# A change to a kernel

A Trainium2 kernel in raw Bass. Each change is traced through the code before it is run; then its result is given, and at the end why.

## The inputs

The reference program's inputs, by name, type and shape:

~~~text
x: float32 [128, 64, 384]
adj: float32 [128, 64, 64]
L0_gnn_W_left: float32 [2, 384, 384]
L0_gnn_W_right: float32 [2, 384, 384]
L0_gnn_W_lin: float32 [2, 384, 384]
L0_gnn_b_lin: float32 [2, 384]
L0_gnn_ln_a: float32 [2, 384]
L0_gnn_ln_b: float32 [2, 384]
L1_gnn_Wl: float32 [2, 384, 384]
L1_gnn_bl: float32 [2, 384]
L1_gnn_Ws: float32 [2, 384, 384]
L1_gnn_bs: float32 [2, 384]
L1_gnn_Wr: float32 [2, 384, 384]
L1_gnn_br: float32 [2, 384]
L1_gnn_ln_w: float32 [2, 384]
L1_gnn_ln_b: float32 [2, 384]
~~~

## The kernel

This version passes the check below. Parts that the changes do not touch are left out, as marked.

~~~python
from contextlib import ExitStack
import numpy as np
import concourse.bass as bass
from concourse import mybir
ALU = mybir.AluOpType
ACT = mybir.ActivationFunctionType
AX = mybir.AxisListType
F32 = mybir.dt.float32
F32R = mybir.dt.float32r
BF16 = mybir.dt.bfloat16
P = 128
NT = 4
TOK = NT * P
STREAMS = 2
# ... lines 15 to 20 stand in the diff
    c = np.zeros((P, C_ALL), np.float32)
    j, i = np.arange(P)[:, None], np.arange(P)[None, :]
# ... lines 23 to 27 left out
def nth(i, unit, per, k):
    return i * (UNITS * per) + (unit * per + k + 1)
# ... lines 30 to 33 left out
class Shared:
    def __init__(self, nc, ctx, H, layers):
        self.H = H
        self.KO = KO = H // P
        self.HC = H + 2
        def sb(name, shape, dt=F32):
            return ctx.enter_context(nc.sbuf_tensor("b_" + name, shape, dt))
        self.const = sb("const", [P, C_ALL])
# ... lines 42 to 47 stand in the diff
        self.bias = sb("bias", [P, 3, layers, H])
        self.gain_f = sb("gain_f", [P, KO])
# ... lines 50 to 54 left out
        self.turn = [ctx.enter_context(nc.psum_tensor(f"b_turn{n}", [P, 512], F32)) for n in range(2)]
        self.work = [ctx.enter_context(nc.psum_tensor(f"b_work{n}", [P, 512], F32)) for n in range(RING)]
        self.score_ps = ctx.enter_context(nc.psum_tensor("b_score_ps", [P, NT, 2, P], F32))
        self.stored = [ctx.enter_context(nc.semaphore(f"b_stored{s}")) for s in range(STREAMS)]
        self.turned, self.turn_read, self.ht_ready, self.score_full = (
            ctx.enter_context(nc.semaphore("b_" + n)) for n in ("turned", "turn_read", "ht_ready", "score_full"))
        self.eye_ready, self.part_set = (ctx.enter_context(nc.semaphore("b_" + n)) for n in ("eye_ready", "part_set"))
        self.folded, self.next_split, self.next_small, self.bank_free = (
# ... lines 63 to 68 stand in the diff
    ht, score_ps = sh.ht[s], sh.score_ps
    for t in range(NT):
        tile = slice(t * P, (t + 1) * P)
        for k in range(sh.KO):
            mm = pe.matmul(score_ps[:, t, :, :], ht[:, k, 0, tile], ht[:, k, :, tile],
                           start=(t % 2 == 0 and k == 0), stop=False, skip_group_check=True)
    mm.then_inc(sh.score_full, 1)
def gated_layers(nc, ctx, sh, x, x_t, adj, adj_t, w_left, w_right, w_lin_t, b_lin, ln_a, ln_b, table, x1,
                 next_w, next_b, next_ln_w, next_ln_b):
    H, KO, HC = sh.H, sh.KO, sh.HC
    const, w_hi, w_lo, x_in, a_tr = sh.const, sh.w_hi, sh.w_lo, sh.x_in, sh.a_tr
    z, turn, score_ps, stored = sh.z, sh.turn, sh.score_ps, sh.stored
    ht_hi, ht_lo = ([h[:, :, half, :] for h in sh.ht] for half in range(2))
    LAYERS = w_left.shape[0]
    B = x.shape[0]
    PASSES = B * x.shape[1] // (TOK * STREAMS)
    SCALE = float(H) ** -0.5
    EPS = 1e-3
    QB, VB = 2 * KO, NT
    WN = QB + 2 * NT
    assert LAYERS == 2 and WN * UNITS % RING == 0 and UNITS * KO % 2 == 0
# ... lines 90 to 95 stand in the diff
        def late(name, shape, dt=F32):
            return ctx.enter_context(nc.sbuf_tensor("g_" + name, shape, dt))
        def sb(name, shape, dt=F32):
            return overlaid.enter_context(nc.sbuf_tensor("g_" + name, shape, dt))
        def sem(name):
            return ctx.enter_context(nc.semaphore("g_" + name))
# ... lines 102 to 116 left out
        foffset = [late(f"foffset{s}", [P, NT]) for s in range(STREAMS)]
        fvar = late("fvar", [P, NT])
        frstd = [late(f"frstd{s}", [P, NT]) for s in range(STREAMS)]
        next_stage = [sb(f"next_stage{n}", [P, KO, H]) for n in range(2)]
        ht_full = sb("ht_full", [P, KO, TOK])
        bias = sb("bias", [P, LAYERS, H])
        x_res = [sb("x_res0", [P, NT, H]), x_res1]
# ... lines 124 to 134 left out
        eye = const[:, C_EYE:C_EYE + P]
# ... lines 136 to 147 left out
        next_stage_in = [sem(f"next_stage_in{n}") for n in range(3)]
        x_split = sem("x_split")
        next_upper, next_split, next_small = sem("next_upper"), sh.next_split, sh.next_small
        x_loaded = [sem(f"x_loaded{s}") for s in range(STREAMS)]
# ... lines 152 to 155 left out
        turned, turn_read, ht_ready = sem("turned"), sem("turn_read"), sem("ht_ready")
# ... lines 157 to 162 left out
        denom_ready, rstd_ready, z_ready = sem("denom_ready"), sem("rstd_ready"), sem("z_ready")
        offset_ready, foffset_ready = sem("offset_ready"), sem("foffset_ready")
# ... lines 165 to 172 left out
        def layer_of(unit):
            return unit % UNITS // STREAMS
        def used(i, use):
            return i * (UNITS * WN) + (use + 1)
        def sync_program(sp):
# ... lines 178 to 207 left out
            def one_pass(i, last):
                for s in range(STREAMS):
                    wait(sp, summed, i * (STREAMS * NT) + (s + 1 - STREAMS) * NT)
                    sp.dma_start(x_res[s][:], x_v[i, s]).then_inc(res_loaded[s], 16)
                    sp.wait_ge(x_split, (i * STREAMS + s + 1) * KO)
                    if not last:
# ... lines 214 to 220 stand in the diff
                        load_adj(i + 1, s)
                    else:
# ... lines 223 to 227 left out
                        store_x1(i, s)
            def store_x1(i, s):
# ... lines 230 to 237 stand in the diff
                    sp.dma_start(a_tr[s][h, :, h], adj_t_v[0, s, b]).then_inc(sh.adj_loaded[s], 16)
            def next_tables():
# ... lines 240 to 254 left out
            def store_last(s):
                store_x1(PASSES - 1, s)
            return store_last
        def tensor_program(pe):
            def turn_block(i, unit, k):
# ... lines 260 to 262 left out
                bank = turn[(s * KO + k) % 2]
                for t in range(NT):
                    mm = pe.transpose(bank[:, t * P:(t + 1) * P], z[s][:, t, k * P:(k + 1) * P], eye)
# ... lines 266 to 280 left out
            def scores(i, unit, turn_next):
# ... lines 282 to 284 left out
                for t in range(NT):
# ... lines 286 to 289 left out
                    for n, (h, q) in enumerate(pairs):
                        mm = pe.matmul(score_ps[:, t, :, :], h, q, start=(n == 0), stop=(n == len(pairs) - 1))
                mm.then_inc(score_full, 1)
            def value(i, unit, t, uses=1):
                layer, s = divmod(unit % UNITS, STREAMS)
                pe.wait_ge((first_split, second_split)[layer], 3)
                bank = work_bank(i, value_use(unit, t))
                pairs = [(h[s][:, k, t * P:(t + 1) * P], w[:, layer, 2, k, :])
                         for k in range(KO) for h, w in three_products(ht_hi, ht_lo, w_hi, w_lo)]
                for n, (h, w) in enumerate(pairs):
                    mm = pe.matmul(bank[:, 0:H], h, w, start=(n == 0), stop=(n == len(pairs) - 1))
                mm.then_inc(work_full, uses)
            def contexts(i, unit):
                pe.wait_ge(prob_lo_ready, nth(i, unit, 1, 0))
                pe.wait_ge(ones_set, nth(i, unit, 1, 0))
                for t in range(NT):
                    pe.wait_ge(v_lo_ready, nth(i, unit, NT, t))
                    bank = work_bank(i, context_use(unit, t))
# ... lines 308 to 322 stand in the diff
                symmetric_scores(pe, sh, 0)
            def one_pass(i, last):
# ... lines 325 to 337 stand in the diff
                        next_scores()
                    contexts(i, unit)
                    if more:
                        for j in range(1, QB):
                            query(i, unit + 1, j).then_inc(work_full, 1)
                        value(i, unit + 1, 0)
                    if turn_next:
                        turn_block(i, unit + 2, 0)
                        turn_block(i, unit + 2, 1)
                    if more:
                        scores(i, unit + 1, turn_next)
            pe.wait_ge(const_in, 16)
            query(0, 0, 0).then_inc(work_full, 1 + NT)
            for j in range(1, QB):
# ... lines 352 to 354 left out
            with pe.Fori(0, PASSES - 1) as i:
                one_pass(i, False)
            one_pass(PASSES - 1, True)
        def scalar_program(act):
            def weight_hi(n):
# ... lines 360 to 366 stand in the diff
            def next_turn_out(k):
                act.wait_ge(sh.turned, k + 1)
                nc.scalar.activation(ht_hi[0][:, k, :], turn[k % 2][:], ACT.Copy).then_inc(sh.turn_read, 1)
            def turn_out(i, unit, k):
                layer, s = divmod(unit % UNITS, STREAMS)
                if layer == 0:
                    act.wait_ge(x_loaded[s], 16 * (i + unit // UNITS + 1))
                    nc.scalar.activation(ht_hi[s][:, k, :], xt_in[s][:, k, :], ACT.Copy).then_inc(turn_read, 1)
                else:
                    act.wait_ge(turned, (i * STREAMS + s) * KO + k + 1)
                    for out in (ht_full[:, k, :], ht_hi[s][:, k, :]):
                        op = nc.scalar.activation(out, turn[(s * KO + k) % 2][:], ACT.Relu,
                                                  bias=shift_f[:, k:k + 1], scale=gain_f[:, k:k + 1])
                    op.then_inc(turn_read, 1)
# ... lines 381 to 391 left out
            def value_hi(i, unit, t):
                act.wait_ge(work_free, used(i, value_use(unit, t)))
                nc.scalar.activation(v_hi[:, t, 0:H], v_full[:, t, :], ACT.Copy).then_inc(v_hi_ready, 1)
            def contexts_out(i, unit):
# ... lines 396 to 398 left out
                for t in range(NT):
                    use = context_use(unit, t)
                    act.wait_ge(work_full, used(i, use))
                    nc.scalar.activation(z[s][:, t, :], work[use % RING][:, 0:HC], ACT.Copy).then_inc(ctx_ready, 1)
            def final_normalise(i, s, tiles=NT):
                act.wait_ge(foffset_ready, i * STREAMS + s + 1)
                for t in range(tiles):
                    nc.scalar.activation(z[s][:, t, 0:H], z[s][:, t, 0:H], ACT.Identity, scale=frstd[s][:, t:t + 1],
                                         bias=foffset[s][:, t:t + 1]).then_inc(x1_ready, 1)
            def normalise(i, s):
                act.wait_ge(offset_ready, i * STREAMS + s + 1)
                for t in range(NT):
                    nc.scalar.activation(z[s][:, t, 0:H], z[s][:, t, 0:H], ACT.Identity, scale=rstd[:, t:t + 1],
                                         bias=offset[:, t:t + 1]).then_inc(z_ready, 1)
            def up_to_contexts(i, unit, last):
                more = not (last and unit == UNITS - 1)
                if more and layer_of(unit + 1) == 1:
                    for k in range(KO):
                        turn_out(i, unit + 1, k)
# ... lines 418 to 430 stand in the diff
                    contexts_out(i, unit)
            def one_pass(i, last):
# ... lines 433 to 559 left out
        def vector_program(dve):
            def weight_lo(n):
                dve.wait_ge(upper_split, n + 1)
                hi, lo = weight_halves[n]
                nc.vector.tensor_tensor(lo, stage[n], hi.bitcast(F32), ALU.subtract).then_inc(first_split, 1)
            def first_x_lo(k):
                dve.wait_ge(turn_read, k + 1)
                nc.vector.tensor_tensor(ht_lo[0][:, k, :], xt_in[0][:, k, :], ht_hi[0][:, k, :].bitcast(F32),
                                        ALU.subtract).then_inc(x_split, 1)
            def turn_lo(i, unit, k):
                s = unit - STREAMS
# ... lines 571 to 576 stand in the diff
                                        ALU.subtract).then_inc(sh.ht_ready, 1)
            def query_lo(i, unit, j):
                d, m = divmod(j, KO)
                dve.wait_ge(q_hi_ready, nth(i, unit, QB, j))
                bank = work[query_use(unit, j) % RING][:].rearrange("p (t i) -> p t i", t=NT)
                op = nc.vector.tensor_tensor(q_lo[:, m, :, d, :], bank, q_hi[:, m, :, d, :].bitcast(F32),
                                             ALU.subtract)
                op.then_inc(work_free, 1)
            def mask_scores(i, unit):
                s = unit % STREAMS
                dve.wait_ge(score_full, nth(i, unit, 1, 0))
                if unit % UNITS < STREAMS:
                    dve.wait_ge(keep_ready[s], i + unit // UNITS + 1)
                nc.vector.tensor_tensor(score_l[:], score_ps[:, :, 0, :], keep_l[s][:], ALU.mult)
                nc.vector.tensor_tensor(score_r[:], score_ps[:, :, 1, :], a_nat[s][:], ALU.mult).then_inc(masked, 1)
                dve.wait_ge(masked, nth(i, unit, 1, 0))
                nc.vector.tensor_tensor(score_l[:], score_l[:], score_r[:], ALU.add).then_inc(score_ready, 1)
# ... lines 594 to 640 left out
            def add_residual(i, s, tiles=range(NT)):
                dve.wait_ge(res_loaded[s], 16 * (i + 1))
                for t in tiles:
                    dve.wait_ge(scaled, i * (STREAMS * NT) + s * NT + t + 1)
                    nc.vector.scalar_tensor_tensor(z[s][:, t, 0:H], z[s][:, t, 0:H], 0.0, x_res[s][:, t, :],
                                                   ALU.max, ALU.add).then_inc(summed, 1)
# ... lines 647 to 649 left out
            def final_var(i, s):
# ... lines 651 to 656 left out
                nc.vector.tensor_tensor(fvar[:], fvar[:], fmv[:, :, 1], ALU.add).then_inc(fvar_ready, 1)
            def final_offset(i, s):
                dve.wait_ge(frstd_ready, i * STREAMS + s + 1)
                nc.vector.scalar_tensor_tensor(foffset[s][:], fmv[:, :, 0], -1.0, frstd[s][:], ALU.mult, ALU.mult)\
                    .then_inc(foffset_ready, 1)
            def one_pass(i, last):
                for unit in range(UNITS):
                    more = not (last and unit == UNITS - 1)
                    layer, s = divmod(unit, STREAMS)
                    if more:
                        variances(i, unit)
# ... lines 668 to 673 stand in the diff
                            gain_and_shift(i, s, 2)
                            gain_and_shift(i, s, 3)
                        up_to_contexts(i, unit + 1, last, s if layer == 1 else None)
            def up_to_contexts(i, unit, last, s):
                more = not (last and unit == UNITS - 1)
                turn_next = more and layer_of(unit + 1) == 1
                if turn_next:
                    turn_lo(i, unit + 1, 0)
# ... lines 682 to 702 stand in the diff
                if more:
                    query_lo(i, unit + 1, 0)
                context_stats(i, unit, 0, more)
                if s is not None:
                    final_stats(i, s, NT - 1)
                context_stats(i, unit, 1, more)
                if s is not None:
# ... lines 710 to 751 left out
def softmax_layers(nc, ctx, sh, gated, x1, adj_t, w_nbr_t, table, out):
    H, KO, HC = sh.H, sh.KO, sh.HC
    const, w_hi, w_lo, x_in, a_tr = sh.const, sh.w_hi, sh.w_lo, sh.x_in, sh.a_tr
    bias, gain_f, shift_f, gain, shift = sh.bias, sh.gain_f, sh.shift_f, sh.gain, sh.shift
    x_loaded, adj_loaded = sh.x_loaded, sh.adj_loaded
    ht, z, turn, score_ps, stored = sh.ht, sh.z, sh.turn, sh.score_ps, sh.stored
    ht_hi, ht_lo = ([h[:, :, half, :] for h in sh.ht] for half in range(2))
    turned, turn_read, ht_ready, score_full = sh.turned, sh.turn_read, sh.ht_ready, sh.score_full
    eye_r, part = sh.eye_r, sh.part
    LAYERS = w_nbr_t[0].shape[0]
    PASSES = x1.shape[0] // (TOK * STREAMS)
    SCALE = float(H) ** -0.5
    SIDES = 3
    VB = NT * SIDES
    WN = VB + NT
    LAST_GT = 1
# ... lines 768 to 773 stand in the diff
    with ExitStack() as block_ctx:
        def sb(name, shape, dt=F32):
            return ctx.enter_context(nc.sbuf_tensor("s_" + name, shape, dt))
        def sem(name):
            return ctx.enter_context(nc.semaphore("s_" + name))
        keep = [[sb(f"keep{s}{n}", [P, NT, P]) for n in range(3)] for s in range(STREAMS)]
        x_res = [sb(f"x_res{s}", [P, NT, H]) for s in range(STREAMS)]
# ... lines 781 to 799 left out
        foffset = [sb(f"foffset{s}", [P, NT]) for s in range(STREAMS)]
        fvar = sb("fvar", [P, NT])
        frstd = [sb(f"frstd{s}", [P, NT]) for s in range(STREAMS)]
        FIRST = 1
        work = sh.work[FIRST:] + sh.work[:FIRST]
# ... lines 805 to 810 stand in the diff
        upper_split, split = sem("upper_split"), sem("split")
        x_copied = [sem(f"x_copied{s}") for s in range(STREAMS)]
# ... lines 813 to 816 left out
        max_ready, bias_ready, sums_ready = sem("max_ready"), sem("bias_ready"), sem("sums_ready")
# ... lines 818 to 821 left out
        stats_ready, mean_ready, total_begun, total_ready, var_ready, rstd_ready, z_ready = (
            sem("stats_ready"), sem("mean_ready"), sem("total_begun"), sem("total_ready"), sem("var_ready"),
            sem("rstd_ready"), sem("z_ready"))
        offset_ready, foffset_ready = sem("offset_ready"), sem("foffset_ready")
        normed, gained, scaled, summed, fstats_ready = sem("normed"), sem("gained"), sem("scaled"), sem("summed"), sem("fstats_ready")
        fmean_ready, fvar_ready, frstd_ready, out_ready = sem("fmean_ready"), sem("fvar_ready"), sem("frstd_ready"), sem("out_ready")
# ... lines 828 to 830 left out
        before = [16 * (PASSES + 1) for _ in range(STREAMS)]
        def freed(i, unit, j):
            return nth(i, unit, WN, j) + RING
        def layer_of(unit):
            return unit % UNITS // STREAMS
        def in_layer(i, unit):
            return (i + unit // UNITS) * STREAMS + unit % STREAMS + 1
        stage = [b[:, 0:KO, 0:H] for b in (x_res[0], x_res[1], x_res[0])]
        block = block_ctx.enter_context(nc.Block())
        @block.sync
        def _(sp):
            store_last = gated_sync(sp)
# ... lines 843 to 849 stand in the diff
                    sp.dma_start(a_tr[s][h, :, h], adj_t_v[i, s, b]).then_inc(adj_loaded[s], 16)
            sp.wait_ge(folded, 1)
            load_weight(0)
            load_weight(1)
            store_last(0)
            sp.wait_ge(split, 1)
            load_weight(2)
            store_last(1)
# ... lines 858 to 869 stand in the diff
                        sp.wait_ge(keep_ready[s], i + 1)
                        load_adj(i + 1, s)
                    if last and s == STREAMS - 1:
                        half = NT // 2
                        sp.wait_ge(out_ready, i * (STREAMS * NT) + NT * s + half)
# ... lines 875 to 877 left out
                    else:
                        sp.wait_ge(out_ready, i * (STREAMS * NT) + NT * (s + 1))
                        sp.dma_start(out_v[i, s], z[s][:, :, 0:H]).then_inc(stored[s], 16)
            one_pass(0, False)
            with sp.Fori(1, PASSES - 1) as i:
                one_pass(i, False)
            one_pass(PASSES - 1, True)
            for s in range(STREAMS):
                sp.wait_ge(stored[s], before[s] + 16 * (PASSES + s))
        @block.tensor
# ... lines 888 to 906 stand in the diff
                return work[(unit * WN + j) % RING]
            def scores(i, unit):
                pe.wait_ge(ht_ready, nth(i, unit, KO, KO - 1))
                pe.wait_ge(sums_ready, nth(i, unit, 1, -1))
                symmetric_scores(pe, sh, unit % STREAMS)
            def fold_parts(i, unit):
                pe.wait_ge(part_copied, nth(i, unit, 1, 0))
                for bank in (0, 2):
                    pe.matmul(score_ps[:, bank:bank + 2, 0, :], eye_r[:], part[:, bank:bank + 2, :],
                              start=False, stop=False, skip_group_check=True)
                for t in range(NT):
                    mm = pe.matmul(score_ps[:, t, 0, :], part[:, t, :], eye_r[:], start=False,
                                   stop=(t == NT - 1), skip_group_check=True)
                mm.then_inc(folded, 1)
            def turn_exponentials(i, unit):
                pe.wait_ge(sums_ready, nth(i, unit, 1, 0))
                for t in range(NT):
                    mm = pe.transpose(turn[0][:, t * P:(t + 1) * P], expo[:, t, :], eye)
                mm.then_inc(exp_turned, 1)
            def values(i, unit, j):
# ... lines 927 to 930 left out
                if side < 2:
                    pe.wait_ge(seeded, nth(i, unit, 2 * NT, 2 * t + side))
                    bank = work[(unit * WN + j) % RING]
                else:
                    bank = work_bank(i, unit, j)
                pairs = [(h[s][:, k, t * P:(t + 1) * P], w[:, layer, side, k, :])
                         for k in range(KO) for h, w in three_products(ht_hi, ht_lo, w_hi, w_lo)]
                for n, (h, w) in enumerate(pairs):
                    mm = pe.matmul(bank[:, 0:H], h, w, start=(n == 0 and side == 2), stop=(n == len(pairs) - 1),
                                   skip_group_check=True)
                mm.then_inc(work_full, 1)
            def contexts(i, unit):
                pe.wait_ge(prob_lo_ready, nth(i, unit, 2, 1))
                for t in range(NT):
                    pe.wait_ge(work_free, freed(i, unit, t * SIDES + 1))
                    bank = work_bank(i, unit, VB + t)
                    pairs = [(p[n][:, t, :], v[:, t, n, :])
                             for n in range(2) for p, v in three_products(prob_hi, prob_lo, v_hi, v_lo)]
                    for n, (p, v) in enumerate(pairs):
                        mm = pe.matmul(bank[:, 0:HC], p, v, start=(n == 0), stop=(n == len(pairs) - 1))
                    mm.then_inc(work_full, 1)
# ... lines 952 to 957 stand in the diff
                    if layer_of(unit) == 1:
# ... lines 959 to 969 stand in the diff
                    if more:
# ... lines 971 to 974 left out
            with pe.Fori(0, PASSES - 1) as i:
                one_pass(i, False)
            one_pass(PASSES - 1, True)
        @block.scalar
        def _(act):
            gated_contexts_out, gated_normalise = gated_scalar(act)
            def weight_hi(n):
                act.wait_ge(stage_in[n], 16)
                nc.scalar.activation(w_hi[:, 1, n], stage[n], ACT.Copy).then_inc(upper_split, 1)
# ... lines 984 to 993 stand in the diff
                    op.then_inc(turn_read, 1)
            def copy_part(i, unit):
                act.wait_ge(score_full, nth(i, unit, 1, 0))
                for b in range(2):
                    h = slice(b * HALF, (b + 1) * HALF)
                    op = nc.scalar.activation(part[h, :, h], score_ps[h, :, 1, h], ACT.Copy)
                op.then_inc(part_copied, 1)
            def exponentials(i, unit):
                if layer_of(unit) == 0:
                    act.wait_ge(folded, nth(i, unit, 1, 0))
                    nc.scalar.activation(raw[0], score_ps[:, :, 0, :], ACT.Exp, scale=SCALE).then_inc(exp_ready, 1)
# ... lines 1005 to 1012 left out
            def probabilities_hi(i, unit):
                for n in range(2):
                    act.wait_ge(prob_ready, nth(i, unit, 2, n))
                    nc.scalar.activation(prob_hi[n][:], side_prob[n], ACT.Copy).then_inc(prob_hi_ready, 1)
            def seed(i, unit, j):
                t, side = value_job(j)
                act.wait_ge(work_free, freed(i, unit, j - RING))
                nc.scalar.activation(work[(unit * WN + j) % RING][:, 0:H], bias[:, side, layer_of(unit), :], ACT.Copy)\
                    .then_inc(seeded, 1)
            def value_hi(i, unit, j):
                t, side = value_job(j)
                act.wait_ge(work_full, nth(i, unit, WN, j))
                nc.scalar.activation(v_hi[:, t, side, 0:H], work[(unit * WN + j) % RING][:, 0:H], ACT.Copy)\
                    .then_inc(v_hi_ready, 1)
            def final_normalise(i, s, tiles=NT):
                act.wait_ge(foffset_ready, i * STREAMS + s + 1)
# ... lines 1029 to 1038 stand in the diff
                seed(i, unit, 0)
                seed(i, unit, 1)
                exponentials(i, unit)
                seed(i, unit, 3)
# ... lines 1043 to 1064 stand in the diff
                if more:
                    copy_part(i, unit + 1)
            def one_pass(i, last, first=False):
                for unit in range(UNITS):
# ... lines 1069 to 1078 stand in the diff
            copy_part(0, 0)
            gated_contexts_out()
            seed(0, 0, 0)
            seed(0, 0, 1)
            exponentials(0, 0)
            seed(0, 0, 3)
            probabilities_hi(0, 0)
            value_hi(0, 0, 0)
            value_hi(0, 0, 1)
            seed(0, 0, 4)
            seed(0, 0, 6)
            gated_normalise(0)
            value_hi(0, 0, 3)
            value_hi(0, 0, 4)
            seed(0, 0, 7)
# ... lines 1094 to 1104 stand in the diff
            one_pass(0, False, first=True)
            with act.Fori(1, PASSES - 1) as i:
                one_pass(i, False)
            one_pass(PASSES - 1, True)
        @block.gpsimd
        def _(pool):
# ... lines 1111 to 1124 left out
            def diagonal(i, unit):
                s = unit % STREAMS
                if layer_of(unit) == 0:
                    pool.wait_ge(keep_ready[s], i + unit // UNITS + 1)
                    pool.wait_ge(sums_ready, nth(i, unit, 1, 0))
                else:
                    pool.wait_ge(exp_turned, in_layer(i, unit))
                nc.gpsimd.tensor_tensor(expo[:], expo[:], keep[s][2][:], ALU.mult).then_inc(diag_ready, 1)
# ... lines 1133 to 1135 left out
            def final_roots(i, s):
                pool.wait_ge(fvar_ready, i * STREAMS + s + 1)
                nc.gpsimd.tensor_tensor(frstd[s][:], fvar[:], power[:], ALU.pow).then_inc(frstd_ready, 1)
            def gain_and_shift(i, s, t):
                done = i * (STREAMS * NT) + s * NT + t + 1
                pool.wait_ge(normed, done)
# ... lines 1142 to 1147 stand in the diff
                    more = not (last and unit == UNITS - 1)
# ... lines 1149 to 1158 stand in the diff
                    if layer == 1:
                        final_roots(i, s)
# ... lines 1161 to 1163 left out
            masks(0, 0, first=True)
# ... lines 1165 to 1170 left out
            diagonal(0, 0)
            masks(0, 1, first=True)
            weight_lo(0)
            weight_lo(1)
            one_pass(0, False, first=True)
            with pool.Fori(1, PASSES - 1) as i:
                one_pass(i, False)
            one_pass(PASSES - 1, True)
        @block.vector
        def _(dve):
# ... lines 1181 to 1189 stand in the diff
                nc.vector.tensor_reduce(row_max[:], score_ps[:, :, 0, :], AX.X, ALU.max).then_inc(max_ready, 1)
                dve.wait_ge(max_ready, done)
                nc.vector.tensor_scalar(exp_bias[:], row_max[:], -SCALE, None, ALU.mult).then_inc(bias_ready, 1)
            def biased_value(i, unit, j):
                layer = layer_of(unit)
                t, side = value_job(j)
                bank = work[(unit * WN + j) % RING]
                if side < 2:
                    dve.wait_ge(v_hi_ready, nth(i, unit, 2 * NT, 2 * t + side))
                    nc.vector.tensor_tensor(v_lo[:, t, side, 0:H], bank[:, 0:H], v_hi[:, t, side, 0:H].bitcast(F32),
                                            ALU.subtract).then_inc(work_free, 1)
# ... lines 1201 to 1260 left out
            def add_residual(i, s, tiles, by_pool=NT):
                dve.wait_ge(x_copied[s], 16 * (i + 1))
                for t in tiles:
                    if t < by_pool:
                        dve.wait_ge(scaled, i * (STREAMS * NT) + s * NT + t + 1)
                    else:
                        dve.wait_ge(own_scaled, t - by_pool + 1)
                    nc.vector.scalar_tensor_tensor(z[s][:, t, 0:H], z[s][:, t, 0:H], 0.0, x_res[s][:, t, :],
                                                   ALU.max, ALU.add).then_inc(summed, 1)
# ... lines 1270 to 1273 left out
            def final_var(i, s):
# ... lines 1275 to 1280 left out
                nc.vector.tensor_tensor(fvar[:], fvar[:], fmv[:, :, 1], ALU.add).then_inc(fvar_ready, 1)
            def final_offset(i, s):
                dve.wait_ge(frstd_ready, i * STREAMS + s + 1)
                nc.vector.scalar_tensor_tensor(foffset[s][:], fmv[:, :, 0], -1.0, frstd[s][:], ALU.mult, ALU.mult)\
                    .then_inc(foffset_ready, 1)
            def final_normalise(i, s):
                dve.wait_ge(foffset_ready, i * STREAMS + s + 1)
                for t in range(NT // 2, NT):
                    nc.vector.tensor_scalar(z[s][:, t, 0:H], z[s][:, t, 0:H], frstd[s][:, t:t + 1], foffset[s][:, t:t + 1],
# ... lines 1290 to 1304 stand in the diff
                    turn_lo(i, unit + 1, 2)
                biased_value(i, unit, 10)
                own_probability(i, unit)
                if s is not None:
                    add_residual(i, s, (0, 1))
                biased_value(i, unit, 11)
                if s is not None:
                    add_residual(i, s, (2, 3))
# ... lines 1313 to 1353 left out
            nc.vector.memset(v_lo[:, :, :, H:HC].bitcast(F32), 0.0)
            biased_value(0, 0, 3)
# ... lines 1356 to 1367 stand in the diff
            gated.residual_and_stats((1,))
            biased_value(0, 0, 10)
# ... lines 1370 to 1373 left out
            one_pass(0, False, first=True)
            with dve.Fori(1, PASSES - 1) as i:
                one_pass(i, False)
            one_pass(PASSES - 1, True)
def resnorm_graph_blocks(nc, x, x_t, adj, adj_t, w, table, out):
    B, S, H = x.shape
    assert S == P // 2 and H % P == 0 and B * S % (TOK * STREAMS) == 0
    x1 = nc.dram_tensor("x1", (B * S, H), F32).ap()
# ... lines 1382 to 1384 left out
        sh = Shared(nc, ctx, H, w["L0_gnn_W_left"].shape[0])
# ... lines 1386 to 1410 left out
~~~

## The check

Each version is built for the chip and then run in the instruction-level simulator with its race detector on. The run must end, and the outputs must be finite and agree with the reference within bounds. A version can fail by a data race, a semaphore race, a deadlock, NaN or inf, wrong values, a read of memory that it has not written, or a refusal by the build. The simulator fills memory that was never written with NaN and refuses most reads of bytes that still belong to an earlier tile.

## Change 1, to the kernel above

~~~diff
--- before.py
+++ after.py
@@ -15,6 +15,8 @@
 UNITS = 4
 RING = 4
 BIG = 1e30
+QUAD = 32
+QUADS = P // QUAD
 C_EYE, C_LE, C_GT, C_LT = 0, 128, 256, 384
 C_ALL = 512
 def constants_table():
@@ -42,6 +44,8 @@
         self.w_hi = sb("w_hi", [P, layers, 3, KO, H], F32R)
         self.w_lo = sb("w_lo", [P, layers, 3, KO, H], F32R)
         self.x_in = [sb(f"x_in{s}", [P, NT, H]) for s in range(STREAMS)]
+        self.x_blocks = [b[:].rearrange("p t h -> p (t h)").rearrange("p (b f) -> p b f", b=TOK // QUAD)
+                         for b in self.x_in]
         self.a_tr = [sb(f"a_tr{s}", [P, NT, P]) for s in range(STREAMS)]
         self.ht = [sb(f"ht{s}", [P, KO, 2, TOK], F32R) for s in range(STREAMS)]
         self.z = [sb(f"z{s}", [P, NT, self.HC]) for s in range(STREAMS)]
@@ -63,6 +67,10 @@
             ctx.enter_context(nc.semaphore("b_" + n)) for n in ("folded", "next_split", "next_small", "bank_free"))
         self.x_loaded = [ctx.enter_context(nc.semaphore(f"b_x_loaded{s}")) for s in range(STREAMS)]
         self.adj_loaded = [ctx.enter_context(nc.semaphore(f"b_adj_loaded{s}")) for s in range(STREAMS)]
+def quarter(q):
+    return slice(q * QUAD, (q + 1) * QUAD)
+def flip_rows(sh, s, k):
+    return sh.x_blocks[s][:, :, k * QUAD:(k + 1) * QUAD]
 def three_products(H_hi, H_lo, W_hi, W_lo):
     return ((H_hi, W_hi), (H_hi, W_lo), (H_lo, W_hi))
 def symmetric_scores(pe, sh, s):
@@ -90,6 +98,7 @@
     x_v = x.rearrange("a n h -> (a n) h").rearrange("(i s t p) h -> i s p t h", s=STREAMS, t=NT, p=P)
     x_t_v = x_t.rearrange("(k p) (i s t) -> i s p k t", p=P, s=STREAMS, t=TOK)
     x1_v = x1.rearrange("(i s t p) h -> i s p t h", s=STREAMS, t=NT, p=P)
+    x1_b = x1.rearrange("(i s b t) (q f) -> i s q t b f", s=STREAMS, b=TOK // QUAD, t=QUAD, q=QUADS)
     adj_v = adj.rearrange("(i s t b) r c -> i s b r t c", s=STREAMS, t=NT, b=2)
     adj_t_v = adj_t.rearrange("(i s t b) r c -> i s b r t c", s=STREAMS, t=NT, b=2)
     with ExitStack() as overlaid:
@@ -214,7 +223,8 @@
                         load_x(i + 1, s)
                     else:
                         sp.wait_ge(stored[s], 16 * 2)
-                        sp.dma_start(x_in[s][:], x1_v[0, s]).then_inc(sh.x_loaded[s], 16)
+                        for q in range(QUADS):
+                            sp.dma_start(sh.x_blocks[s][quarter(q)], x1_b[0, s, q]).then_inc(sh.x_loaded[s], 16)
                 for s in range(STREAMS):
                     sp.wait_ge(prob_ready, nth(i, 2 + s, 1, 0))
                     if not last:
@@ -230,8 +240,9 @@
                 sp.wait_ge(x1_ready, i * (STREAMS * NT) + NT * (s + 1))
                 sp.dma_start(x1_v[i, s], z[s][:, :, 0:H]).then_inc(stored[s], 16)
             def next_weights(n):
-                sp.dma_start(next_stage[n % 2][:], next_w[n][0].rearrange("(k p) o -> p k o", p=P))\
-                    .then_inc(next_stage_in[n], 16)
+                rows = next_w[n][0].rearrange("(q k p) o -> q p k o", q=QUADS, k=KO)
+                for q in range(QUADS):
+                    sp.dma_start(next_stage[n % 2][quarter(q)], rows[q]).then_inc(next_stage_in[n], 16)
             def next_adj(s):
                 for b in range(2):
                     h = slice(b * 64, b * 64 + 64)
@@ -308,15 +319,6 @@
                     for n, (p, v) in enumerate(three_products(prob_hi, prob_lo, v_hi, v_lo)):
                         mm = pe.matmul(bank[:, 0:HC], p[:, t, :], v[:, t, :], start=(n == 0), stop=(n == 2))
                     mm.then_inc(work_full, 1)
-            def next_turn(k):
-                pe.wait_ge(sh.x_loaded[0], 16)
-                if k < 2:
-                    pe.wait_ge(turn_read, nth(PASSES - 1, UNITS - 1, KO, KO - 1))
-                else:
-                    pe.wait_ge(sh.ht_ready, k - 1)
-                for t in range(NT):
-                    mm = pe.transpose(turn[k % 2][:, t * P:(t + 1) * P], x_in[0][:, t, k * P:(k + 1) * P], eye)
-                mm.then_inc(sh.turned, 1)
             def next_scores():
                 pe.wait_ge(sh.ht_ready, KO)
                 pe.wait_ge(score_ready, nth(PASSES - 1, UNITS - 1, 1, 0))
@@ -325,13 +327,8 @@
                 for unit in range(UNITS):
                     more = not (last and unit == UNITS - 1)
                     turn_next = unit < STREAMS
-                    if not more:
-                        next_turn(0)
-                        next_turn(1)
                     for t in range(1, NT):
                         value(i, unit, t, uses=1 if more or t < NT - 1 else 2)
-                        if not more and t == 2:
-                            next_turn(2)
                     if more:
                         query(i, unit + 1, 0).then_inc(work_full, 1)
                     else:
@@ -360,7 +357,7 @@
                 act.wait_ge(stage_in[n], 16)
                 nc.scalar.activation(weight_halves[n][0], stage[n], ACT.Copy).then_inc(upper_split, 1)
             def next_weight_hi(n):
-                act.wait_ge(next_stage_in[n], 16)
+                act.wait_ge(next_stage_in[n], 16 * QUADS)
                 last_use = value_use(1, NT - 1) if n == 2 else query_use(1, QB - 1)
                 act.wait_ge(work_full, used(PASSES - 1, last_use))
                 nc.scalar.activation(w_hi[:, 0, n], next_stage[n % 2][:], ACT.Copy).then_inc(next_upper, 1)
@@ -418,13 +415,12 @@
                 if not more:
                     next_turn_out(0)
                     next_turn_out(1)
+                    next_turn_out(2)
                 exponentials(i, unit)
                 value_hi(i, unit, 0)
                 value_hi(i, unit, 1)
                 probabilities_hi(i, unit)
                 value_hi(i, unit, 2)
-                if not more:
-                    next_turn_out(2)
                 value_hi(i, unit, 3)
                 if more:
                     query_hi(i, unit + 1, 0)
@@ -571,6 +567,14 @@
                 dve.wait_ge(turn_read, nth(i, unit, KO, k))
                 nc.vector.tensor_tensor(ht_lo[s][:, k, :], ht_full[:, k, :], ht_hi[s][:, k, :].bitcast(F32),
                                         ALU.subtract).then_inc(ht_ready, 1)
+            def next_flip(k):
+                dve.wait_ge(sh.x_loaded[0], 16 * QUADS)
+                if k < 2:
+                    dve.wait_ge(turn_read, nth(PASSES - 1, UNITS - 1, KO, KO - 1))
+                else:
+                    dve.wait_ge(sh.ht_ready, k - 1)
+                nc.vector.transpose(turn[k % 2][:].rearrange("p (b t) -> p b t", b=TOK // QUAD), flip_rows(sh, 0, k))\
+                    .then_inc(sh.turned, 1)
             def next_turn_lo(k):
                 dve.wait_ge(sh.turn_read, k + 1)
                 nc.vector.tensor_tensor(ht_lo[0][:, k, :], turn[k % 2][:], ht_hi[0][:, k, :].bitcast(F32),
@@ -668,6 +672,9 @@
                         deviations(i, unit)
                         for j in range(1, QB):
                             query_lo(i, unit + 1, j)
+                            if last and unit == UNITS - 2 and j == QB - 2:
+                                next_flip(0)
+                                next_flip(1)
                             if layer == 1 and j in (2, 3):
                                 gain_and_shift(i, s, j - 2)
                         if layer == 1:
@@ -682,21 +689,23 @@
                 biased_value(i, unit, 0)
                 if turn_next:
                     turn_lo(i, unit + 1, 1)
-                if s is not None:
+                if s is not None and more:
                     add_residual(i, s)
                 if turn_next:
                     turn_lo(i, unit + 1, 2)
-                mask_scores(i, unit)
                 if not more:
                     next_turn_lo(0)
+                    next_flip(2)
+                    next_turn_lo(1)
+                    next_turn_lo(2)
+                mask_scores(i, unit)
                 biased_value(i, unit, 1)
                 probabilities(i, unit)
                 biased_value(i, unit, 2)
-                if not more:
-                    next_turn_lo(1)
-                    next_turn_lo(2)
                 probabilities_lo(i, unit)
                 biased_value(i, unit, 3, uses=1 if more else 2)
+                if not more:
+                    add_residual(i, s)
                 if s is not None:
                     for t in range(NT - 1):
                         final_stats(i, s, t)
@@ -768,6 +777,7 @@
     HALF = P // 2
     assert LAYERS == 2 and WN * UNITS % RING == 0 and UNITS * KO % 2 == 0
     x_v = x1.rearrange("(i s t p) h -> i s p t h", s=STREAMS, t=NT, p=P)
+    x_b = x1.rearrange("(i s b t) (q f) -> i s q t b f", s=STREAMS, b=TOK // QUAD, t=QUAD, q=QUADS)
     out_v = out.rearrange("a n h -> (a n) h").rearrange("(i s t p) h -> i s p t h", s=STREAMS, t=NT, p=P)
     adj_t_v = adj_t.rearrange("(i s t b) r c -> i s b r t c", s=STREAMS, t=NT, b=2)
     gated_sync, gated_tensor, gated_scalar, gated_gpsimd, gated_vector = gated
@@ -805,6 +815,7 @@
         eye = const[:, C_EYE:C_EYE + P]
         raw = [b[:].rearrange("p (t i) -> p t i", t=NT) for b in turn]
         side_prob = (raw[1], raw[0])
+        flipped = [score_ps[:, 2 * b:2 * b + 2].rearrange("p t d j -> p (t d j)") for b in range(2)]
         def over_tiles(c):
             return const[:, c:c + P].unsqueeze(1).to_broadcast([P, NT, P])
         stage_in = [sem(f"stage_in{n}") for n in range(SIDES)]
@@ -843,7 +854,8 @@
             def load_weight(n):
                 sp.dma_start(stage[n], w_nbr_t[n][1].rearrange("(k p) o -> p k o", p=P)).then_inc(stage_in[n], 16)
             def load_x(i, s):
-                sp.dma_start(x_in[s][:], x_v[i, s]).then_inc(x_loaded[s], 16)
+                for q in range(QUADS):
+                    sp.dma_start(sh.x_blocks[s][quarter(q)], x_b[i, s, q]).then_inc(x_loaded[s], 16)
             def load_adj(i, s):
                 for b in range(2):
                     h = slice(b * 64, b * 64 + 64)
@@ -858,12 +870,10 @@
             sp.wait_ge(split, SIDES)
             def one_pass(i, last):
                 for s in range(STREAMS):
-                    sp.wait_ge(x_loaded[s], 16 * (i + 1))
                     wait(sp, summed, i * (STREAMS * NT) + (s + 1 - STREAMS) * NT)
-                    sp.dma_start(x_res[s][:], x_in[s][:]).then_inc(x_copied[s], 16)
+                    sp.dma_start(x_res[s][:], x_v[i, s]).then_inc(x_copied[s], 16)
                     if not last:
                         sp.wait_ge(turned, nth(i, s, KO, KO - 1))
-                        sp.wait_ge(x_copied[s], 16 * (i + 1))
                         load_x(i + 1, s)
                 for s in range(STREAMS):
                     if not last:
@@ -888,19 +898,15 @@
         def _(pe):
             gated_tensor(pe)
             def turn_block(i, unit, k):
-                layer, s = divmod(unit % UNITS, STREAMS)
-                src = x_in[s] if layer == 0 else z[s]
-                if layer == 0:
-                    pe.wait_ge(x_loaded[s], i * 16 + 16 * (unit // UNITS + 1))
-                else:
-                    pe.wait_ge(z_ready, i * (STREAMS * NT) + NT * (s + 1))
+                s = unit % STREAMS
+                pe.wait_ge(z_ready, i * (STREAMS * NT) + NT * (s + 1))
                 if k < 2:
                     pe.wait_ge(prob_lo_ready, nth(i, unit - 1, 2, 1))
                 else:
                     pe.wait_ge(ht_ready, nth(i, unit, KO, k - 2))
                 bank = turn[(unit * KO + k) % 2]
                 for t in range(NT):
-                    mm = pe.transpose(bank[:, t * P:(t + 1) * P], src[:, t, k * P:(k + 1) * P], eye)
+                    mm = pe.transpose(bank[:, t * P:(t + 1) * P], z[s][:, t, k * P:(k + 1) * P], eye)
                 mm.then_inc(turned, 1)
             def work_bank(i, unit, j):
                 pe.wait_ge(work_free, freed(i, unit, j - RING))
@@ -952,6 +958,7 @@
             def one_pass(i, last):
                 for unit in range(UNITS):
                     more = not (last and unit == UNITS - 1)
+                    turn_next = more and layer_of(unit + 1) == 1
                     fold_parts(i, unit)
                     for j in range(4):
                         values(i, unit, j)
@@ -959,11 +966,11 @@
                         turn_exponentials(i, unit)
                     for j in range(4, 9):
                         values(i, unit, j)
-                    if more:
+                    if turn_next:
                         turn_block(i, unit + 1, 0)
                         turn_block(i, unit + 1, 1)
                     values(i, unit, 9)
-                    if more:
+                    if turn_next:
                         turn_block(i, unit + 1, 2)
                     for j in range(10, VB):
                         values(i, unit, j)
@@ -984,10 +991,11 @@
             def turn_out(i, unit, k):
                 layer, s = divmod(unit % UNITS, STREAMS)
                 act.wait_ge(turned, nth(i, unit, KO, k))
+                if layer == 0:
+                    nc.scalar.activation(ht_hi[s][:, k, :], flipped[k % 2], ACT.Copy).then_inc(turn_read, 1)
+                    return
                 bank = turn[(unit * KO + k) % 2]
-                if layer == 0:
-                    nc.scalar.activation(ht_hi[s][:, k, :], bank[:], ACT.Copy).then_inc(turn_read, 1)
-                else:
+                if layer == 1:
                     for out_ in (ht_hi[s][:, k, :], bank[:]):
                         op = nc.scalar.activation(out_, bank[:], ACT.Relu, bias=shift_f[:, k:k + 1],
                                                   scale=gain_f[:, k:k + 1])
@@ -1029,10 +1037,10 @@
                 for t in range(tiles):
                     nc.scalar.activation(z[s][:, t, 0:H], z[s][:, t, 0:H], ACT.Identity, scale=frstd[s][:, t:t + 1],
                                          bias=foffset[s][:, t:t + 1]).then_inc(out_ready, 1)
-            def normalise(i, unit, more):
+            def normalise(i, unit, tiles):
                 layer, s = divmod(unit, STREAMS)
                 act.wait_ge(offset_ready, nth(i, unit, 1, 0))
-                for t in range(NT if layer == 0 or more else LAST_GT):
+                for t in tiles:
                     nc.scalar.activation(z[s][:, t, 0:H], z[s][:, t, 0:H], ACT.Identity, scale=rstd[:, t:t + 1],
                                          bias=offset[:, t:t + 1]).then_inc((z_ready, normed)[layer], 1)
             def first_half(i, unit):
@@ -1043,22 +1051,26 @@
                 value_hi(i, unit, 0)
                 value_hi(i, unit, 1)
                 seed(i, unit, 4)
-                seed(i, unit, 6)
             def second_half(i, unit, more, tail):
-                value_hi(i, unit, 3)
-                value_hi(i, unit, 4)
-                seed(i, unit, 7)
+                flip_next = more and layer_of(unit + 1) == 0
+                turn_next = more and layer_of(unit + 1) == 1
                 probabilities_hi(i, unit)
+                value_hi(i, unit, 6)
+                seed(i, unit, 9)
+                if flip_next:
+                    turn_out(i, unit + 1, 0)
+                value_hi(i, unit, 7)
+                seed(i, unit, 10)
+                if flip_next:
+                    turn_out(i, unit + 1, 1)
                 if tail:
                     gated_normalise(1)
-                value_hi(i, unit, 6)
-                seed(i, unit, 9)
-                value_hi(i, unit, 7)
-                seed(i, unit, 10)
+                if turn_next:
+                    turn_out(i, unit + 1, 0)
+                    turn_out(i, unit + 1, 1)
+                value_hi(i, unit, 9)
                 if more:
-                    for k in range(KO):
-                        turn_out(i, unit + 1, k)
-                value_hi(i, unit, 9)
+                    turn_out(i, unit + 1, 2)
                 value_hi(i, unit, 10)
                 if tail:
                     weight_hi(2)
@@ -1069,10 +1081,16 @@
                     more = not (last and unit == UNITS - 1)
                     if more:
                         first_half(i, unit + 1)
-                    normalise(i, unit, more)
-                    if more:
+                        seed(i, unit + 1, 6)
+                        normalise(i, unit, (0, 1))
+                        value_hi(i, unit + 1, 3)
+                        normalise(i, unit, (2, 3))
+                        value_hi(i, unit + 1, 4)
+                        seed(i, unit + 1, 7)
                         second_half(i, unit + 1, not (last and unit == UNITS - 2), first and unit == 0)
-                    if unit >= STREAMS:
+                    else:
+                        normalise(i, unit, range(LAST_GT))
+                    if last and unit >= STREAMS:
                         final_normalise(i, unit - STREAMS, tiles=NT if more else NT // 2)
             act.wait_ge(sh.part_set, 1)
             act.wait_ge(sh.next_small, 16 * 7)
@@ -1094,11 +1112,12 @@
             weight_hi(0)
             value_hi(0, 0, 6)
             seed(0, 0, 9)
+            turn_out(0, 1, 0)
             value_hi(0, 0, 7)
             seed(0, 0, 10)
-            for k in range(KO):
-                turn_out(0, 1, k)
+            turn_out(0, 1, 1)
             value_hi(0, 0, 9)
+            turn_out(0, 1, 2)
             value_hi(0, 0, 10)
             copy_part(0, 1)
             weight_hi(1)
@@ -1142,6 +1161,11 @@
                 nc.gpsimd.tensor_tensor(z[s][:, t, 0:H], z[s][:, t, 0:H], gain[:], ALU.mult).then_inc(gained, 1)
                 pool.wait_ge(gained, done)
                 nc.gpsimd.tensor_tensor(z[s][:, t, 0:H], z[s][:, t, 0:H], shift[:], ALU.add).then_inc(scaled, 1)
+            def final_normalise(i, s):
+                pool.wait_ge(foffset_ready, i * STREAMS + s + 1)
+                for t in range(NT):
+                    nc.gpsimd.tensor_scalar(z[s][:, t, 0:H], z[s][:, t, 0:H], frstd[s][:, t:t + 1],
+                                            foffset[s][:, t:t + 1], ALU.mult, ALU.add).then_inc(out_ready, 1)
             def one_pass(i, last, first=False):
                 for unit in range(UNITS):
                     layer, s = divmod(unit, STREAMS)
@@ -1149,10 +1173,16 @@
                     roots(i, unit)
                     if first and unit == 0:
                         gated_final_roots(1)
+                    if unit == 0 and not first:
+                        final_normalise(i - 1, 1)
+                    if unit == UNITS - 1 and not last:
+                        final_normalise(i, 0)
                     if layer == 1:
                         for t in range(NT if more else LAST_GT):
                             gain_and_shift(i, s, t)
-                    if more:
+                            if t == 1:
+                                diagonal(i, unit + 1)
+                    elif more:
                         diagonal(i, unit + 1)
                     if first and unit == 0:
                         weight_lo(2)
@@ -1181,9 +1211,18 @@
             gated = gated_vector(dve)
             def turn_lo(i, unit, k):
                 s = unit % STREAMS
+                full = flipped[k % 2] if layer_of(unit) == 0 else turn[(unit * KO + k) % 2][:]
                 dve.wait_ge(turn_read, nth(i, unit, KO, k))
-                nc.vector.tensor_tensor(ht_lo[s][:, k, :], turn[(unit * KO + k) % 2][:],
-                                        ht_hi[s][:, k, :].bitcast(F32), ALU.subtract).then_inc(ht_ready, 1)
+                nc.vector.tensor_tensor(ht_lo[s][:, k, :], full, ht_hi[s][:, k, :].bitcast(F32),
+                                        ALU.subtract).then_inc(ht_ready, 1)
+            def flip_block(i, unit, k):
+                s = unit % STREAMS
+                dve.wait_ge(x_loaded[s], 16 * QUADS * (i + unit // UNITS + 1))
+                dve.wait_ge(sums_ready, nth(i, unit, 1, -1))
+                if k >= 2:
+                    dve.wait_ge(ht_ready, nth(i, unit, KO, k - 2))
+                nc.vector.transpose(flipped[k % 2].rearrange("p (b t) -> p b t", b=TOK // QUAD), flip_rows(sh, s, k))\
+                    .then_inc(turned, 1)
             def maximum(i, unit):
                 done = in_layer(i, unit)
                 dve.wait_ge(folded, nth(i, unit, 1, 0))
@@ -1290,15 +1329,23 @@
                                             ALU.mult, ALU.add).then_inc(last_ready, 1)
             def up_to_contexts(i, unit, last, s):
                 more = not (last and unit == UNITS - 1)
+                flip_next = more and layer_of(unit + 1) == 0
+                turn_next = more and layer_of(unit + 1) == 1
                 probabilities(i, unit)
                 for j in range(3, 6):
                     biased_value(i, unit, j)
+                    if flip_next and j < 5:
+                        flip_block(i, unit + 1, j - 3)
                 probabilities_lo(i, unit)
                 biased_value(i, unit, 6)
                 biased_value(i, unit, 7)
+                if flip_next:
+                    turn_lo(i, unit + 1, 0)
+                    flip_block(i, unit + 1, 2)
                 biased_value(i, unit, 8)
                 if more:
-                    turn_lo(i, unit + 1, 0)
+                    turn_lo(i, unit + 1, 1 if flip_next else 0)
+                if turn_next:
                     turn_lo(i, unit + 1, 1)
                 biased_value(i, unit, 9)
                 if more:
@@ -1356,12 +1403,15 @@
             gated.gain_and_shift(2)
             biased_value(0, 0, 4)
             gated.gain_and_shift(3)
+            flip_block(0, 1, 0)
             biased_value(0, 0, 5)
+            flip_block(0, 1, 1)
             biased_value(0, 0, 6)
             gated.residual_and_stats((0,))
             biased_value(0, 0, 7)
+            turn_lo(0, 1, 0)
+            flip_block(0, 1, 2)
             biased_value(0, 0, 8)
-            turn_lo(0, 1, 0)
             turn_lo(0, 1, 1)
             biased_value(0, 0, 9)
             turn_lo(0, 1, 2)
~~~

### Trace

**Step 1. Hunks in order.**
1. QUAD=32, QUADS=4.
2. `x_blocks`: a view of `x_in`. With KO=3 (the blocks use k = 0, 1, 2), H=384, so [128, 16, 96].
3. `quarter`, `flip_rows`.
4. `x1_b`: DRAM view of x1.
5. The gated tail loads `x_in` by four DMAs; `sh.x_loaded` rises by 64.
6. `next_weights`: four DMAs with permuted rows.
7. PE `next_turn` and its calls removed.
8. `next_weight_hi` waits 64.
9. `next_turn_out(2)` moved up.
10. `next_flip` on DVE writes `turn`, increments `sh.turned`; calls placed in unit 2 and unit 3; the last `add_residual` moves.
11. Softmax: `x_b`, `flipped` on `score_ps`, four-part `load_x`, `x_res` from DRAM, waits dropped.
12. PE `turn_block` serves layer 1 only; `flip_block` on DVE serves layer 0.
13. Activation order changes; `normalise` is split; `final_normalise` goes to Pool except in the last pass.
14. Pool's `diagonal` moves after t == 1.

**Step 2. Do the values still agree?** Partition q*32+t of `x_blocks` holds, at (b, f), x1[b*32+t, q*96+f]. `flip_rows(s, k)` takes f = k*32..k*32+31, sixteen 32-wide blocks. A 32×32 transpose gives partition q*32+f', column b*32+t: feature q*96+k*32+f' of token b*32+t. For k=2, q=3, f'=31 that is feature 383. `next_w[n][0]` as `"(q k p) o -> q p k o"` puts row q*96+k*32+p at partition q*32+p, slot k. These match. Scores contract over all features, so the permutation cancels. Layer 1 turns `z` on PE and `load_weight` keeps the (k p) order for `[1]`. The residual comes from `x_v`, in natural order. Values agree.

**Step 3. Shapes and operands.** A quarter of the destination is [32, 16, 96]; `x1_b[0, s, q]` is [t=32, b=16, f=96]. Weights: [32, 3, 384] on both sides. `score_ps` is 4·2·128 floats = 4096 bytes, two banks; `flipped[b]` is 512 floats, one bank. The transpose reads fp32 SBUF and writes fp32 PSUM; the Trainium skill's PSUM page allows VectorE 4-byte writes there. The skill's VectorE page lists the 32×32 transpose as going to SBUF and says nothing further on a PSUM output, so this stays a small risk. Pool's `tensor_scalar` has only SBUF operands.

**Step 4. Is `turn` free at `next_flip`, and `x_in` full?** `next_flip(0)` and `(1)` run at unit 2, j=4 of the last pass. They wait 64 on `sh.x_loaded[0]`, exactly four DMAs of 16, then `turn_read` for unit 3, k=2. Gated `turn_lo` reads `ht_full`, not the bank, so activation's reads are the last. `next_flip(2)` reuses `turn[0]` after `sh.ht_ready` >= 1, that is after `next_turn_lo(0)`.

The stream-0 load in sp needs `x_split` and `stored[0]` >= 32, neither of which needs unit 3. No cycle.

**Step 5. Does the removal of PE's `next_turn` lose an order on `ht[0]`?** PE formerly signalled after its own reads of `ht[0]`; DVE now signals. Activation writes `ht_hi[0]` in `up_to_contexts(i, 3)`. The preceding `up_to_contexts(i, 2)` ended in `contexts_out(i, 2)`, which waits `work_full` of contexts that PE issues after `value(i, 2, *)`. Matmuls complete in program order, so those reads are over. `next_turn_lo` follows through `turn_read`. Closed by `act.wait_ge(work_full, used(i, use))`.

**Step 6. Can `next_turn_out(2)` before `exponentials` hang?** Activation waits `sh.turned` 3. DVE reaches `next_flip(2)` after `biased_value(3, 0)`, fed by PE's `value(i, unit + 1, 0)` of unit 2, and after `next_turn_lo(0)`, fed by `next_turn_out(0)`. `mask_scores` comes afterwards and frees the exponentials. `next_scores` needs `ht_ready` 3 and `score_ready`; both arrive. The moved `add_residual(i, s)` has s=0 and still precedes `final_stats`.

**Step 7. `score_ps` as flip target.** `flip_block(0, 1, 0)` waits `sums_ready` nth(0,1,1,-1) = 1, the same wait that guards PE `scores`. k=0 and k=2 share bank 0; k=2 waits `ht_ready` 4, after `turn_lo(0,1,0)`. `scores` waits `ht_ready` nth(..., KO-1), so all reads of both banks end first. Its start matmuls at t=0 and t=2 clear each bank's bits, so engine-written data is overwritten. The in-between reads of bank 0 and writes of bank 1 are in different banks.

**Step 8. `turned` has two incrementers.** Unit 1: DVE takes 4..6. Unit 2: PE takes 7..9, after `prob_lo_ready` of unit 1, which DVE issues behind its flips. Unit 4: DVE takes 13..15 after `sums_ready` of unit 3, which needs unit 3's `ht_ready` and so PE's 12. Each handover is ordered.

**Step 9. Activation against DVE, prologue.** `turn_out(0,1,0)` needs 4: the flip precedes `biased_value(5)`. Seed 10 needs `biased_value(6)`, which needs `value_hi(6)`, done. `turn_out(1)` needs 5, issued before `biased_value(6)`. DVE `biased_value(7)` needs `value_hi(7)`, before seed 10. `flip_block(2)` follows `turn_lo(0)`; `turn_out(2)` is after `value_hi(9)`; `biased_value(9)` precedes `turn_lo(2)`. No cycle.

In the loop, flips follow jobs 3 and 4 and the same chain holds. For layer 1, PE blocks 0 and 1 wait `prob_lo_ready`, and `turn_out` 0 and 1 come after seed 10, which needs only job 6.

**Step 10. Sync waits dropped.** `load_x(i+1, s)` overwrites `x_in` after `turned`, now the flips' completion; `x_res` no longer reads `x_in`. `x_res[s]` is guarded by `summed`, and the first use over `stage` by `split` >= 3. x1[0, s] was ordered by `stored[s]` >= 32 on sp. For later passes x1[i, s] is read after `load_x` read those rows; no new store follows. Whether `stored` counts cover those rows stands in unseen lines.

**Step 11. Pool's `final_normalise`.** Pass i stream 0 runs at unit 3; stream 1 at unit 0 of pass i+1; the last pass stays on activation and DVE. Every tile is normalised once. `out_ready` passes from Pool to activation through Pool's later `final_roots`, `frstd_ready` and `foffset_ready`, so that is ordered. `foffset[s]` is rewritten only after a later `frstd_ready` from Pool. `z[0]` reuse by unit 4 waits on the store; Pool needs only `roots(i, 3)` before, whose contexts precede unit 4's. The masks lines of Pool are left out; `load_adj(i+1, 1)` waits behind this store, and where its consumer sits is not visible.

**Step 12. `diagonal` after t == 1.** It waits for normalise tiles 0 and 1, which activation issues after seed 6; seed 6 needs `biased_value(2)`, which DVE runs before `probabilities`. With LAST_GT=1, no diagonal is issued at the end, as needed.

**Step 13. Weighing.** No fault was followed to its end. The riskiest new access is the DVE transpose into `score_ps`, closed by `dve.wait_ge(sums_ready, nth(i, unit, 1, -1))` and the `ht_ready` wait of `scores`. Remaining doubts are the transpose's PSUM form and Pool's unseen masks position. The forecast is a pass.

Verdict before the run: it passes the check (chance of passing: 76 in 100).

### Result

The version failed with a data race.

~~~text
RaceCondition: Single-core race (core 0)
WRITE(s_x_res1) without proper synchronization with prior op READ(g_x_res0) which is DVE instruction #1259, but this WRITE is only synchronized with DVE instructions through #1258. The current op is SDMA packets on HWDGE queue of SP (qSPDynamicHW) engines 0,1,2,3,4,5,6,7,8,9,10,11,12,13,14,15 (#154 on engine 0).
Prior Instruction I-6406 : DVE TensorScalarPtr wait:S[g_scaled]>=57 out=[dt.float32@b_z0_set:[[1544, 128], [1, 384]]] in=[dt.float32@b_z0_set:[[1544, 128], [1, 384]], 0, dt.float32@g_x_res0_set:[[1536, 128], [1, 384]]] op0=AluOpType.max reverse0=False op1=AluOpType.add reverse1=False apply_transpose=False is_tensor_scalar_addr=False is_scalar_tensor_tensor=True is_tensor_tensor_scan=False negate_second_output=False  update:S[g_summed]++1
Current Instruction I-228 :  SP DMACopy out=[dt.float32@s_x_res1_set:[[1536, 128], [384, 3], [1, 384]]] in=[dt.float32@in_L1_gnn_Wr_set+147456:[[384, 128], [49152, 3], [1, 384]]] queue=qSPDynamicHW mode=Copy oob_is_err=True cce_op=AluOpType.bypass single_packet=False ant_dge_precooked=True  update:S[s_stage_in1]+=16
~~~

## Trying a fix

`load_weight(1)` writes `stage[1]`, which is `x_res[1]`, named `s_x_res1`. The message says its bytes meet `g_x_res0`, read by DVE instruction #1259. That read waits `g_scaled` for 57 = 7*8 + 0*4 + 0 + 1: tile 0 of stream 0 in the last gated pass. SP issues the load after `sp.wait_ge(folded, 1)`. Before the change, `add_residual` preceded `mask_scores`, whose `score_ready` PE awaits in `next_scores`, so `folded` covered the read. The second hunk of `up_to_contexts` put `add_residual(i, s)` after `biased_value(i, unit, 3, ...)`, the last DVE result that PE's contexts await; hence the order only through #1258. SP must wait until all four tiles are read: `g_summed` >= 7*8 + 4 = 60. Waiting at the overwriting load keeps the moved residual. `load_weight(0)` wrote `s_x_res0` without a report, so it stays.

~~~diff
--- before.py
+++ after.py
@@ -266,5 +266,7 @@
             def store_last(s):
                 store_x1(PASSES - 1, s)
-            return store_last
+            def residual_read():
+                sp.wait_ge(summed, (PASSES - 1) * (STREAMS * NT) + NT)
+            return residual_read, store_last
         def tensor_program(pe):
             def turn_block(i, unit, k):
@@ -851,5 +853,5 @@
         @block.sync
         def _(sp):
-            store_last = gated_sync(sp)
+            residual_read, store_last = gated_sync(sp)
             def load_weight(n):
                 sp.dma_start(stage[n], w_nbr_t[n][1].rearrange("(k p) o -> p k o", p=P)).then_inc(stage_in[n], 16)
@@ -863,4 +865,5 @@
             sp.wait_ge(folded, 1)
             load_weight(0)
+            residual_read()
             load_weight(1)
             store_last(0)
~~~

The count 60 is reached only by the fourth residual tile of stream 0, and later increments come from the same DVE queue behind it, so the load follows every read of `g_x_res0`. No deadlock is expected: those residuals need no second-layer weight. The remaining risk is an overlap that this race hid, such as an early Pool write in unseen lines into a tile laid after `s_x_res1`, or the transpose into PSUM and the reordered softmax chains. Chance of passing: 72 in 100.

The patched version passed the check.

The run bears out the missing order: with `residual_read()` before `load_weight(1)`, the same check passes. The patch cures the fault and keeps the moved residual. It gives up the overlap of the second weight load with those four residual tiles. The next SP job, `store_last(0)`, waited already for `x1_ready` of all four tiles, which comes after their residuals. That `biased_value` 3 is the last DVE result PE awaits rests partly on left-out lines. The patched version was not run on a chip.

## Why change 1 failed

The deciding rule comes from the code and the message: a DMA into reused bytes must be ordered, by its own wait or through a chain of waits, after every earlier read of them by another engine. The Trainium skill's page "Trainium Architecture — The Big Picture" calls unsynchronised concurrent access to the same memory a real hazard.

Before the change the order was indirect. DVE ran the residual ahead of `mask_scores`, so `score_ready` came after the reads and led through `next_scores`, `score_full`, `copy_part` and `part_copied` to `folded`.

On a chip weights could replace residual input; whether timing exposes it was not run.

The trace in hindsight. Step 6 stopped short: "The moved `add_residual(i, s)` has s=0 and still precedes `final_stats`." It checked the consumer of the sums, but not who reuses the buffer that the moved instruction reads, nor which signals its old place ahead of `mask_scores` had carried.

Step 10 looked at `stage` only for the softmax `x_res` loads, through `split`, and did not consider gated `x_res0`. The printed code enters `sb("x_res0", ...)` in `overlaid` and builds softmax `stage` on its own `x_res`. Exact addresses are not printed, but the overlay made that pair one to check, and `folded` is the only wait printed between the gated SP program and the first weight loads. Step 13 weighed the change without this pair among its doubts.

To carry over. When a change moves a read later on its engine, list the signals issued between its old place and its new one, and check that every write that reuses the read's bytes, by a DMA or another engine and under an overlaid name too, is still ordered after the read, directly or through a chain of waits.
